# A change to a kernel

A Trainium2 kernel in raw Bass. Each change is traced through the code before it is run; then its result is given, and at the end why.

## The inputs

From the reference program:

~~~python
kernel_name = 'mk_seq_preln_d1_jaxref_r8_d914cf'
_drawn_inputs = setup_inputs
def setup_inputs(seed: int=0):
    np.random.seed(seed)
    _w = jnp.asarray
    def _L0_attn_setup():
        import jax, jax.numpy as jnp
        import numpy as np
        N_HEADS = 16
        HEAD_DIM = 64
        DIM = 128
        BATCH = 2
        SEQ = 256
        key = jax.random.key(seed)
        ks = jax.random.split(key, 6)
        hd = N_HEADS * HEAD_DIM
        scale_in = 1.0 / np.sqrt(DIM)
        scale_out = 1.0 / np.sqrt(hd)
        return {'x': jax.random.normal(ks[0], (BATCH, SEQ, DIM), dtype=jnp.float32), 'Wq': jax.random.normal(ks[1], (DIM, hd), dtype=jnp.float32) * scale_in, 'Wk': jax.random.normal(ks[2], (DIM, hd), dtype=jnp.float32) * scale_in, 'Wv': jax.random.normal(ks[3], (DIM, hd), dtype=jnp.float32) * scale_in, 'Wo': jax.random.normal(ks[4], (hd, DIM), dtype=jnp.float32) * scale_out, 'bo': jnp.zeros((DIM,), dtype=jnp.float32)}
    _L0_attn_in = _L0_attn_setup()
    def _L0_ffn_setup():
        import jax, jax.numpy as jnp
        import numpy as np
        NUM_EXPERTS = 160
        TOP_K = 8
        ROUTED_SCALE = 2.5
        HIDDEN = 128
        INTER = 64
        key = jax.random.key(seed)
        ks = jax.random.split(key, 7)
        B, S = (1, 256)
        return {'hidden_states': jax.random.normal(ks[0], (B, S, HIDDEN), dtype=jnp.float32), 'router_w': jax.random.normal(ks[1], (NUM_EXPERTS, HIDDEN), dtype=jnp.float32) * 0.02, 'expert_bias': jnp.zeros((NUM_EXPERTS,), dtype=jnp.float32), 'w_gate': jax.random.normal(ks[2], (NUM_EXPERTS, INTER, HIDDEN), dtype=jnp.float32) * 0.02, 'w_down': jax.random.normal(ks[3], (NUM_EXPERTS, HIDDEN, INTER), dtype=jnp.float32) * 0.02, 'w_gate_shared': jax.random.normal(ks[4], (INTER, HIDDEN), dtype=jnp.float32) * 0.02, 'w_down_shared': jax.random.normal(ks[5], (HIDDEN, INTER), dtype=jnp.float32) * 0.02}
    _L0_ffn_in = _L0_ffn_setup()
    _d = {'L0_attn_x': _L0_attn_in['x'], 'L0_attn_Wq': _L0_attn_in['Wq'], 'L0_attn_Wk': _L0_attn_in['Wk'], 'L0_attn_Wv': _L0_attn_in['Wv'], 'L0_attn_Wo': _L0_attn_in['Wo'], 'L0_attn_bo': _L0_attn_in['bo'], 'L0_ffn_router_w': _L0_ffn_in['router_w'], 'L0_ffn_expert_bias': _L0_ffn_in['expert_bias'], 'L0_ffn_w_gate': _L0_ffn_in['w_gate'], 'L0_ffn_w_down': _L0_ffn_in['w_down'], 'L0_ffn_w_gate_shared': _L0_ffn_in['w_gate_shared'], 'L0_ffn_w_down_shared': _L0_ffn_in['w_down_shared']}
    _x0 = _d['L0_attn_x']
    _d['L0_attn_x'] = jax.random.normal(jax.random.fold_in(jax.random.key(seed), 1), (16, 256, 128), dtype=_x0.dtype)
    del _x0
    return _d
def setup_inputs(seed=0):
    import zlib
    import numpy as np
    out = dict(_drawn_inputs(seed))
    spreads = {'L0_attn_bo': (0.0, 0.1), 'L0_ffn_expert_bias': (0.0, 0.578)}
    factors = {'L0_ffn_router_w': 3.685,
     'L0_ffn_w_gate': 3.522,
     'L0_ffn_w_down': 3.508,
     'L0_ffn_w_gate_shared': 3.117,
     'L0_ffn_w_down_shared': 3.07}
    for name, (base, spread) in spreads.items():
        noise = np.random.default_rng([zlib.crc32(name.encode()), seed]).standard_normal(out[name].shape)
        drawn = base * np.exp(spread * noise) if base else spread * noise
        out[name] = jnp.asarray(drawn.astype(out[name].dtype))
    for name, factor in factors.items():
        out[name] = (out[name] * factor).astype(out[name].dtype)
    return out
~~~

## The kernel

This version passes the check below. Parts that the changes do not touch are left out, as marked.

~~~python
import concourse.bass as bass
from concourse import mybir
from contextlib import ExitStack
F32 = mybir.dt.float32
F32R = mybir.dt.float32r
BF16 = mybir.dt.bfloat16
I32 = mybir.dt.int32
U32 = mybir.dt.uint32
ALU = mybir.AluOpType
ACT = mybir.ActivationFunctionType
AX = mybir.AxisListType
P = 128
B, SEQ, D = 16, 256, 128
H, DH = 16, 64
G = H // 2
T = B * SEQ
NT = T // P
TB = SEQ // P
E, INTER, TOPK = 160, 64, 8
ROUTED_SCALE = 2.5
EPS = 1e-5
NSTEP = B * G
HB = 64
NBLK = T * TOPK // HB + 2 * E
GB = 8
RW = GB * HB // P
RING = 4
YR = 4
W_EARLY, W_LATE = 5, 4
ACT_EARLY, ACT_LATE = 7, 28
E_LATE = 20
SEQ_BLK = SEQ * TOPK // HB
SEALED = B - 2
FRESH = E + SEALED * SEQ_BLK
COMBINE_FROM = 10
STORE_LAG = 5
NGRP = NBLK // GB
CLEAR = NBLK * HB // 1024
CLEAR_A = 22
BC = -(-NBLK // P)
TURNS = NGRP // RING
assert NGRP % RING == 0 and (TURNS - COMBINE_FROM) % YR == 0 and NT % YR == 0
assert (E + 2 * SEQ_BLK) * HB <= CLEAR_A * 1024 and CLEAR % 2 == 0 and CLEAR_A % 2 == 0
TILES_BY = [3 * j // 2 for j in range(TURNS - COMBINE_FROM + 1)]
assert RING * COMBINE_FROM >= (E + SEQ_BLK) // GB + RING and TURNS - COMBINE_FROM == B and TILES_BY[-1] % YR == 0
LEAD, LATE_RANKS, LATE_TABLE = 4, 3, 33
TILES = [0, 2, 1, 3, 4, 6, 5, 7]
SCAT = [1, 2, 1, 2, 2, 3, 3, 2]
SCAT_G = 1
WIN = 3
MARK = 2.0 ** 22
HALF_UP = 0.5 - 0.5 / HB
WIN_LATE = FRESH // P
TABLE_A = 3
assert sum(SCAT) == TB * TOPK and FRESH % (RING * GB) == 0
assert NBLK == FRESH + E + 2 * SEQ_BLK and WIN_LATE + WIN >= BC and TABLE_A <= WIN_LATE
def build(nc, x, wq, wk, wv, wo, bo, rwT, ebias, wgd, wgsT, wdsT, out):
    slot_x = nc.dram_tensor("slot_x", [NBLK * HB, D], F32).ap()
    block_y = nc.dram_tensor("block_y", [NBLK * HB, D], F32).ap()
    ffn_xT = nc.dram_tensor("ffn_xT", [B * D, SEQ], F32).ap()
    with ExitStack() as ctx:
        def sb(name, shape, dt=F32, at=ctx):
            return at.enter_context(nc.sbuf_tensor(name, shape, dt))
        def sem(name):
            return ctx.enter_context(nc.semaphore(name))
        def wait(eng, s, value):
            if not isinstance(value, int) or value > 0:
                eng.wait_ge(s, value)
        def copied_by_dve(n):
            if not isinstance(n, int):
                return W_LATE
            if n == 0:
                return 0
            return W_EARLY if n < ACT_EARLY else GB if n < ACT_LATE else W_LATE
        def act_copies(n):
            if not isinstance(n, int):
                return n - (ACT_LATE - ACT_EARLY)
            return min(n, ACT_EARLY) if n < ACT_LATE else n - (ACT_LATE - ACT_EARLY)
        held = {}
        def wait_apart(eng, s, value):
            if isinstance(value, int):
                wait(eng, s, value)
            else:
                eng.reg_mov(held[eng], value)
                eng.wait_ge(consts, 5)
                eng.wait_ge(s, held[eng])
# ... lines 87 to 99 left out
        with actx:
            def sa(name, shape, dt=F32):
                return sb(name, shape, dt, actx)
# ... lines 103 to 110 left out
            newest = sa("newest", [P, E])
            xn2T = sa("xn2T", [D, SEQ])
            z_sb = sa("z_sb", [P, TB, E])
            repl = sa("repl", [P, TB, E])
# ... lines 115 to 151 left out
            v_sb = sa("v_sb", [P, 2, TB, 2, P])
            p_sb = sa("p_sb", [P, 2, 2, TB, SEQ])
            pT_sb = sa("pT_sb", [P, 2, 2, TB, SEQ])
            oT_sb = sa("oT_sb", [P, 2, SEQ])
            negmax = sa("negmax", [P, 2, 2, TB])
            rowsum = sa("rowsum", [P, 2, 2, TB])
# ... lines 158 to 161 left out
            rs1 = sa("rs1", [P, TB])
            qk_sb = sa("qk_sb", [P, 2, 2, SEQ])
            xn1 = sa("xn1", [P, TB, D])
            xnT_hi = sa("xnT_hi", [D, SEQ], F32R)
            xnT_lo = sa("xnT_lo", [D, SEQ], F32R)
            wq_hi = sa("wq_hi", [D, H * DH], F32R)
            wq_lo = sa("wq_lo", [D, H * DH], F32R)
# ... lines 169 to 176 left out
        yg = sb("yg", [P, YR, TOPK, D])
        acc = sb("acc", [P, YR, D])
        xbT = sb("xbT", [D, 2, RW, P])
        h_b = sb("h_b", [P, 2, GB // 2, HB])
        y_b = sb("y_b", [P, 2, RW, D])
        w_b = sb("w_b", [P, RING, GB, INTER + D])
        xb = sb("xb", [P, RING, RW, D])
        blk_i = sb("blk_i", [P, NBLK], I32)
        tok_idx = sb("tok_idx", [P, 2, YR, TOPK], U32)
        w_all = sb("w_all", [P, E, INTER + D])
        xs = xn2_src[:].rearrange("p i d -> p (i d)")
        hs = x_res[0:INTER, NT:NT + TB, :].rearrange("p i d -> p (i d)")
        def bank(name, n=1, c=ctx):
            return c.enter_context(nc.psum_tensor(name, [P, n, 512], F32))
        psS = bank("psS", 2)
        psT = bank("psT", 2)
        psY = bank("psY")
        psVM = bank("psVM")
        psO = bank("psO")
        psA = bank("psA")
        consts = sem("consts")
        s = {}
        for name in """x0_in x_in wq_in wk_in wv_in c_in we_in zfill_a zfill_b yfill w_hi_ok w_lo_ok
                ln1_st ln1_ag ln1_ve ln1_rs ln1_xn xt_ps xt_hi xt_lo
                yq_ps qk_ok v_ps v_ok s_ps nm_ok p_ok ri_ok pn_ok pna_ok pnd_ok t_ps pt0_ok pt1_ok o_ps ot_ok ao_ps
                xb_ok x1_ok ln2_st ln2_ag ln2_ve ln2_rs ln2_xn x2t_ps x2t_ok x2_st xs_in seal_ok lg_ps z_ok ez_ok den_ok
                pr_ok top_ok rep_ok mask_ok rk_ps d_ok s8_ok su_ok xs_ok eo_ok ti_ok eq_ok eqw_ok
                wc_ok wi_ok wn_ok we_ok wr_ok scat scat_l
                b_ps b_dve b_pool tab_ok new_ok scan_ok fn_ok sh_ok mv_ok dq_ok pl_ok nw_ok st_ok bw_ok ow_ok le_ok fr_ok fx_ok
                be_ok pa_ok pb_ok pab_ok pcd_ok pc_ok pd_ok po_ok
                w_cp wa_cp xt2_ps xt2_ok g_ps h_ok y_ps y_ok
                idx_cp sh_ps hs_ok sho_ps shared_ok yw_ok y4_ok y2_ok ys_ok acc_ok""".split():
            s[name] = sem(name)
        ld = [sem(f"load{i}") for i in range(RING)]
        sty = [sem(f"store_y{i}") for i in range(2)]
        gat = [sem(f"gather{i}") for i in range(YR)]
        sto = [sem(f"store_out{i}") for i in range(YR)]
        def experts_of(eng, n, first=0, count=GB):
            _, chosen = nc.values_load_multi_w_load_instructions(
                blk_i[0:1, bass.ds(n * GB + first, count)], [eng.engine], min_val=0, max_val=E - 1,
                skip_runtime_bounds_check_because="the table holds min(expert, E - 1) of experts from 0")
            return chosen
        def live(b, g, lag, last=NSTEP):
            return not isinstance(b, int) or 0 <= G * b + g - lag < last
        def seq(b, lag):
            return not isinstance(b, int) or 0 <= b - lag < B
        def is_last(b, lag):
            return isinstance(b, int) and b - lag == B - 1
        def sequences(eng, body):
            body(0)
            body(1)
            body(2)
            body(3)
            with eng.Fori(4, B) as b:
                body(b)
            body(B)
            body(B + 1)
            body(B + 2)
        def heads(m, k):
            return m[:, k // 2 * 8 + k % 2:k // 2 * 8 + 8:2, :]
        def probs_transposed(eng, copy, h, g, u):
            wait(eng, s["t_ps"], 2 * u + h + 1)
            wait(eng, s["o_ps"], u - 1)
            copy(pT_sb[:, (g - 3) % 2, h].rearrange("p a t -> p (a t)"), psT[:, h, :]).then_inc(s[f"pt{h}_ok"], 1)
        block = ctx.enter_context(nc.Block())
        @block.sync
        def _(sp):
# ... lines 244 to 257 left out
            def cleared(rows, c, n):
                v = rows.rearrange("(c p k) d -> p c (k d)", p=P, k=8)
                return v[:, bass.ds(c, n), :], zero[:, :].unsqueeze(1).broadcast_to([P, n, 8 * D])
# ... lines 261 to 274 left out
            sp.wait_ge(s["v_ps"], G // 2 * B)
            sp.wait_ge(s["xt_lo"], B + 1)
            for i in range(E_LATE // 10):
                sp.dma_start(w_all[:, 10 * i:10 * i + 10], wgd[:, 10 * i:10 * i + 10]).then_inc(s["we_in"], 16)
# ... lines 279 to 281 left out
            def load_group(it, r, first):
                n = RING * it + r
                if not first:
                    sp.wait_ge(s["xt2_ps"], n - RING + 1)
                sp.dma_start(xb[:, r].rearrange("p k d -> p (k d)"),
                             xv[bass.ds(n, 1)].rearrange("o p f -> (o p) f")).then_inc(ld[r], 16)
            def store_y(n, par):
                sp.wait_ge(s["y_ok"], n + 1)
                sp.dma_start(yv[bass.ds(n, 1)].rearrange("o p f -> (o p) f"),
                             y_b[:, par].rearrange("p k d -> p (k d)")).then_inc(sty[par], 16)
            def turn(it, chunk=None):
                for r in range(RING):
                    load_group(it, r, False)
                    store_y(RING * it + (r - STORE_LAG), (r - STORE_LAG) % 2)
                if chunk is not None:
                    wait(sp, s["sh_ps"], chunk)
                    sp.dma_start(xs, xT[chunk]).then_inc(s["xs_in"], 16)
            xT = ffn_xT.rearrange("(b p) t -> b p t", p=D)
            ov = out.rearrange("b s d -> (b s) d").rearrange("(n p) d -> n p d", p=P)
            def store_out(n, r):
                sp.wait_ge(s["acc_ok"], n + 1)
                sp.dma_start(ov[bass.ds(n, 1)].rearrange("o p d -> (o p) d"), acc[:, r, :]).then_inc(sto[r], 16)
# ... lines 304 to 331 left out
        def _(pe):
            def split_product(dst, wsl, xsl, last):
                for n, (a, c) in enumerate(((0, 0), (0, 1), (1, 0))):
                    m = pe.matmul(dst, wsl[a], xsl[c], start=(n == 0), stop=(n == 2))
                if last is not None:
                    m.then_inc(last, 1)
            def scores(par):
                for qt in range(TB):
                    for h in range(2):
                        r = slice(h * DH, (h + 1) * DH)
                        m = pe.matmul(psS[:, h, qt * SEQ:(qt + 1) * SEQ], qk_sb[r, par, 0, qt * P:(qt + 1) * P],
                                      qk_sb[r, par, 1, :], start=True, stop=True)
                        if qt == TB - 1:
                            m.then_inc(s["s_ps"], 1)
            def body(b, steps=G):
                for g in range(steps):
                    step = G * b + g
                    if live(b, g, 0):
                        if g == 0:
                            wait(pe, s["xt_hi"], b + 1)
                            wait(pe, s["xt_lo"], b + 1)
                        wait(pe, s["qk_ok"], step)
                        cols = slice(g * P, (g + 1) * P)
                        for i, (hi, lo) in enumerate(((wq_hi, wq_lo), (wk_hi, wk_lo))):
                            split_product(psY[:, 0, i * SEQ:(i + 1) * SEQ], (hi[:, cols], lo[:, cols]),
                                          (xnT_hi[:], xnT_lo[:]), s["yq_ps"] if i == 1 else None)
                    if live(b, g, 3):
                        u = step - 3
                        for h in range(2):
# ... lines 361 to 363 left out
                            for qt in range(TB):
                                for kt in range(TB):
                                    m = pe.transpose(psT[:, h, kt * SEQ + qt * P:kt * SEQ + (qt + 1) * P],
                                                     p_sb[:, (g - 3) % 2, h, qt, kt * P:(kt + 1) * P], ident[:])
                            m.then_inc(s["t_ps"], 1)
                    if live(b, g, 4):
                        u = step - 4
                        wait(pe, s["ot_ok"], u + 1)
# ... lines 372 to 385 left out
                    if g == 1 and isinstance(b, int) and b == B:
                        pe.wait_ge(s["be_ok"], SEALED)
                        pe.wait_ge(s["qk_ok"], NSTEP)
                        table(psY[:, 0, :], 0, TABLE_A)
                    if g == 4 and seq(b, 1):
                        values_read(b, 2)
                        ffn_transposes(b)
                    if g == 6 and seq(b, 1):
                        values_read(b, 3)
                        logits(b)
                    if g == 6 and live(b, g, 0):
                        wait(pe, s["ot_ok"], step - 3)
                        input_transpose(b + 1)
                    if live(b, g, 1):
                        u = step - 1
                        wait(pe, s["qk_ok"], u + 1)
                        wait(pe, s["p_ok"], 4 * u)
                        scores((g - 1) % 2)
                    if live(b, g, 3):
                        u = step - 3
                        wait(pe, s["pt0_ok"], u + 1)
                        wait(pe, s["pt1_ok"], u + 1)
                        wait(pe, s["ot_ok"], u)
                        if g == 7 and live(b, g, 0):
                            wait(pe, s["xt_lo"], b + 2)
                        for kt in range(TB):
                            for h in range(2):
                                m = pe.matmul(psO[h * DH:(h + 1) * DH, 0, 0:SEQ],
                                              v_sb[:, (g - 3) // 2 % 2, kt, (g - 3) % 2, h * DH:(h + 1) * DH],
                                              pT_sb[:, (g - 3) % 2, h, kt, :], start=(kt == 0), stop=(kt == TB - 1))
                        m.then_inc(s["o_ps"], 1)
                    if g % 2 == 0 and live(b, g, 0):
                        values(b, g)
            def values(b, g):
                wait(pe, s["v_ok"], G // 2 * b + g // 2)
                if g == 0 and seq(b, 2):
                    wait(pe, s["d_ok"], b - 1)
                if g == 4 and seq(b, 1):
                    wait(pe, s["x2t_ok"], b)
                if g == 6 and seq(b, 1):
                    wait(pe, s["z_ok"], b)
                for i in range(TB):
                    r = slice(i * P, (i + 1) * P)
                    c = slice(g * P, (g + 2) * P)
                    split_product(psVM[:, 0, i * 2 * P:(i + 1) * 2 * P], (xnT_hi[:, r], xnT_lo[:, r]),
                                  (wv_hi[:, c], wv_lo[:, c]), s["v_ps"] if i == TB - 1 else None)
            def values_read(b, n):
                wait(pe, s["v_ok"], min(G // 2 * b + n, G // 2 * B) if isinstance(b, int) else G // 2 * b + n)
            def ffn_transposes(b):
                wait(pe, s["ln2_xn"], TB * b)
                for i in range(TB):
                    m = pe.transpose(psVM[:, 0, i * P:(i + 1) * P], xn2[:, i, :], ident[:])
                m.then_inc(s["x2t_ps"], 1)
            def logits(b):
                wait(pe, s["x2t_ok"], b)
                for i in range(TB):
                    m = pe.matmul(psVM[:, 0, i * E:(i + 1) * E], xn2T[:, i * P:(i + 1) * P], rw_sb[:],
                                  start=True, stop=True)
                m.then_inc(s["lg_ps"], 1)
            def ranks(ps):
                for i in range(TB):
                    o = ps[:, i * E:(i + 1) * E]
                    m = pe.matmul(o, tri[:], mask[:, i, :], start=True, stop=(i == 0))
                    for j in range(i):
                        m = pe.matmul(o, ones_bf[:], mask[:, j, :], start=False, stop=(j == i - 1))
                o = ps[:, TB * E:(TB + 1) * E]
                for j in range(TB):
                    m = pe.matmul(o, ones_bf[:], mask[:, j, :], start=(j == 0), stop=(j == TB - 1))
                m.then_inc(s["rk_ps"], 1)
            def table(ps, c0, c1):
                for c in range(c0, c1):
                    n = min(P, NBLK - c * P)
                    m = pe.matmul(ps[:, (c - c0) * P:(c - c0) * P + n], blk_e[:, c:c + 1].broadcast_to([P, P]), ident[:, 0:n],
                                  start=True, stop=True)
                m.then_inc(s["b_ps"], 1)
            def input_transpose(b):
                wait(pe, s["ln1_xn"], TB * (b + 1))
                for i in range(TB):
                    m = pe.transpose(psO[:, 0, SEQ + i * P:SEQ + (i + 1) * P], xn1[:, i, :], ident[:])
                m.then_inc(s["xt_ps"], 1)
            held[pe] = pe.alloc_register("pe_wait")
            pe.wait_ge(consts, 5)
# ... lines 468 to 475 left out
            def shared_hidden(n):
                pe.wait_ge(s["xs_in"], 16 * (n + 1))
                pe.matmul(psT[0:INTER, 1, 0:SEQ], wgs_sb[:], xs, start=True, stop=True).then_inc(s["sh_ps"], 1)
            def shared_out(n):
                for i in range(TB):
                    m = pe.matmul(psT[:, 0, i * P:(i + 1) * P], hs[:, i * P:(i + 1) * P], wds_sb[:], start=True, stop=True)
                m.then_inc(s["sho_ps"], 1)
            hidden = h_b[:].rearrange("p a k t -> p a (k t)")
            def hidden_place(i):
                c = i % 2 + 2 * (i // 4)
                return slice(i // 2 % 2 * INTER, (i // 2 % 2 + 1) * INTER), slice(c * HB, (c + 1) * HB)
            def transposes(it, r, n):
                par = r % 2
                pe.wait_ge(ld[r], 16 * (it + 1))
                wait(pe, s["xt2_ok"], n - 1)
                for i in range(RW):
                    m = pe.transpose(psT[:, par, i * P:(i + 1) * P], xb[:, r, i, :], ident[:])
                m.then_inc(s["xt2_ps"], 1)
            def gates(r, n, share=True):
                par = r % 2
                pe.wait_ge(s["xt2_ok"], n + 1)
                wait(pe, s["w_cp"], n)
                if share and copied_by_dve(n) < GB:
                    pe.wait_ge(s["wa_cp"], act_copies(n) + 1)
                wait(pe, s["h_ok"], n - 1)
                for i in TILES:
                    half, cols = hidden_place(i)
                    m = pe.matmul(psS[half, par, cols], w_b[:, RING - 1 - r, i, 0:INTER],
                                  xbT[:, par, :, i * P // GB:(i + 1) * P // GB], start=True, stop=True)
                m.then_inc(s["g_ps"], 1)
            def downs(r, n):
                par = r % 2
                ps = ((psY, psVM), (psO, psA))[par]
                wait_apart(pe, s["y_ok"], n - 1)
                wait_apart(pe, s["h_ok"], n + 1)
                for i in TILES:
                    half, cols = hidden_place(i)
                    m = pe.matmul(ps[i // 2 % 2][i % 2 * HB:(i % 2 + 1) * HB, 0, i // 4 * D:(i // 4 + 1) * D],
                                  hidden[half, par, cols], w_b[half, RING - 1 - r, i, INTER:], start=True, stop=True)
                m.then_inc(s["y_ps"], 1)
# ... lines 516 to 571 left out
        def _(act):
# ... lines 573 to 578 left out
            def body(b, steps=G):
                for g in range(steps):
                    step = G * b + g
                    if live(b, g, 0):
                        wait(act, s["yq_ps"], step + 1)
                        wait(act, s["s_ps"], 2 * (step - 1))
                        act.copy(qk_sb[:, g % 2].rearrange("p a t -> p (a t)"), psY[:, 0, :]).then_inc(s["qk_ok"], 1)
                    if live(b, g, 3):
                        for h in range(2):
                            probs_transposed(act, act.copy, h, g, step - 3)
                    if g % 2 == 1 and live(b, g, 0):
                        wait(act, s["v_ps"], G // 2 * b + g // 2 + 1)
                        wait(act, s["o_ps"], step - 3)
                        act.copy(v_sb[:, g // 2 % 2].rearrange("p t a d -> p (t a d)"), psVM[:, 0, :]).then_inc(s["v_ok"], 1)
                    if g == 4 and seq(b, 1):
                        ffn_input(b)
                    if live(b, g, 2):
                        u = step - 2
                        wait(act, s["ri_ok"], u + 1)
                        pq = p_sb[:, (g - 2) % 2, 1, 1, :]
                        act.activation(pq, pq, ACT.Copy, scale=rinv[:, (g - 2) % 2, 1, 1:2]).then_inc(s["pna_ok"], 1)
                    if live(b, g, 1):
                        u = step - 1
                        wait(act, s["t_ps"], 2 * u - 2)
                        wait(act, s["ri_ok"], u - 1)
                        for h in range(2):
                            wait(act, s["nm_ok"], 2 * u + h + 1)
                            for qt in range(TB):
                                act.activation(p_sb[:, (g - 1) % 2, h, qt, :], psS[:, h, qt * SEQ:(qt + 1) * SEQ], ACT.Exp,
                                               bias=negmax[:, (g - 1) % 2, h, qt:qt + 1], scale=1.0,
                                               accum_out=rowsum[:, (g - 1) % 2, h, qt:qt + 1]).then_inc(s["p_ok"], 1)
# ... lines 610 to 613 left out
            def ffn_input(b):
                wait(act, s["x2t_ps"], b)
                wait(act, s["lg_ps"], b - 1)
                wait(act, s["x2_st"], 16 * (b - 1))
                act.copy(xn2T[:], psVM[:, 0, 0:SEQ]).then_inc(s["x2t_ok"], 1)
            def keep_input(b):
                wait(act, s["x2t_ok"], b)
                act.dma_start(ffn_xT.rearrange("(b p) t -> b p t", p=D)[bass.ds(b - 1, 1)].rearrange("o p t -> (o p) t"),
                              xn2T[:]).then_inc(s["x2_st"], 16)
            def exponentials(b):
                wait(act, s["z_ok"], b)
                act.activation(z_sb[:], z_sb[:], ACT.Exp, scale=-1.0).then_inc(s["ez_ok"], 1)
# ... lines 626 to 630 left out
            def shared(n):
                act.wait_ge(s["sh_ps"], n + 1)
                wait(act, s["sho_ps"], n)
                act.activation(hs, psT[0:INTER, 1, 0:SEQ], ACT.Silu).then_inc(s["hs_ok"], 1)
            def evac(r, n):
                par = r % 2
                act.wait_ge(s["xt2_ps"], n + 1)
                wait(act, s["g_ps"], n - 1)
                act.copy(xbT[:, par].rearrange("p a t -> p (a t)"), psT[:, par, :]).then_inc(s["xt2_ok"], 1)
            def silu(r, n):
                par = r % 2
                act.wait_ge(s["g_ps"], n + 1)
                wait(act, s["y_ps"], n - 1)
                act.activation(h_b[:, par].rearrange("p k t -> p (k t)"), psS[:, par, 0:GB // 2 * HB],
                               ACT.Silu).then_inc(s["h_ok"], 1)
            def outputs(r, n, first):
                par = r % 2
                act.wait_ge(s["y_ps"], n + 1)
                if not first:
                    act.wait_ge(sty[par], 8 * (n - par))
                for k in range(2):
                    m = act.copy(y_b[:, par, k::2, :], ((psY, psVM), (psO, psA))[par][k][:, 0, 0:RW // 2 * D].rearrange("p (a d) -> p a d", d=D))
                m.then_inc(s["y_ok"], 1)
            def weights_of(r, n):
                first = copied_by_dve(n)
                for i, e in enumerate(experts_of(act, n, first, GB - first), first):
                    m = act.copy(w_b[:, RING - 1 - r, i, :], w_all[:, bass.ds(e, 1), :].rearrange("p o i -> p (o i)"))
                m.then_inc(s["wa_cp"], 1)
# ... lines 659 to 700 left out
        def _(pool):
# ... lines 702 to 711 left out
            def inverse_deviation(b, which, mv, ve, rs):
                wait_apart(pool, s[which + "_ag"], b + 1)
                pool.tensor_scalar(ve[:], mv[:, :, 1], EPS, 1.0, ALU.add, ALU.mult).then_inc(s[which + "_ve"], 1)
                wait(pool, s[which + "_ve"], b + 1)
                pool.tensor_tensor(rs[:], ve[:], half[:], ALU.pow).then_inc(s[which + "_rs"], 1)
# ... lines 717 to 730 left out
            def body(b):
                for g in range(G):
                    step = G * b + g
                    if live(b, g, 2):
                        u = step - 2
                        wait_apart(pool, s["ri_ok"], u + 1)
# ... lines 737 to 740 left out
                    if g == 1 and seq(b, 2) and not is_last(b, 2):
                        wait_apart(pool, s["ln2_xn"], TB * (b - 1))
                        wait_apart(pool, s["scat"], 16 * TB * TOPK * (b - 2))
                        pool.tensor_scalar(xn2_src[:], xn2[:], 1.0, 1.0, ALU.mult, ALU.mult).then_inc(s["xs_ok"], 1)
                    if g == 2 and live(b, g, 0):
                        if isinstance(b, int) and b == 0:
                            pool.wait_ge(s["c_in"], 16 * (4 + 2 * TB))
                        wait(pool, s["ln1_xn"], TB * (b + 1))
                        xr = x_res[:, bass.ds(b * TB, TB), :]
                        pool.tensor_tensor(xr, xr, bo_sb[:], ALU.add).then_inc(s["xb_ok"], 1)
                    if g == 3 and seq(b, 1):
                        inverse_deviation(b - 1, "ln2", mv2, ve2, rs2)
                    scatter(b, g)
                    if g == 4 and live(b, g, 0):
                        inverse_deviation(b + 1, "ln1", mv1, ve1, rs1)
            def scatter(b, g):
                k = (g - SCAT_G) % G
                lag = 2 if g >= SCAT_G else 3
                if k < len(SCAT) and seq(b, lag):
                    last = is_last(b, lag)
                    if k == 0:
# ... lines 762 to 767 left out
                    late = isinstance(b, int) and b - lag >= SEALED
                    k0 = sum(SCAT[:k])
                    for n in range(k0, k0 + SCAT[k]):
                        i, j = n // TOPK, n % TOPK
                        pool.indirect_dma_start(slot_x, bass.IndirectOffsetOnAxis(ap=slot_u[:, int(last), i, j:j + 1], axis=0),
# ... lines 773 to 778 left out
            def slots_of(n, par):
                pool.tensor_copy(tok_idx[:, par], pos_u[:, bass.ds(n, YR), :]).then_inc(s["idx_cp"], 1)
# ... lines 781 to 793 left out
            def gathers(q, par, last):
                for r in range(YR):
                    gather(YR * q + r, YR // TB * q + r // TB, par, r)
                    if r == YR - 1 and not last:
                        slots_of(YR * q + YR, 1 - par)
                if not last:
                    wait_apart(pool, s["idx_cp"], q + 2)
# ... lines 801 to 805 left out
                for par in range(2):
                    gathers(2 * i + par, par, False)
            gathers(NT // YR - 2, 0, False)
            gathers(NT // YR - 1, 1, True)
        @block.vector
        def _(dve):
            def ln_stats(b, which, st, mv):
                if which == "ln2":
                    wait_apart(dve, s["x1_ok"], b + 1)
                for i in range(TB):
                    src = x_res[:, bass.ds(b * TB + i, 1), :].rearrange("p o d -> p (o d)")
                    m = dve.bn_stats(st[:, i, :], src)
                m.then_inc(s[which + "_st"], 1)
                wait_apart(dve, s[which + "_st"], b + 1)
                for i in range(TB):
                    m = dve.bn_aggr(mv[:, i, :], st[:, i, :])
                m.then_inc(s[which + "_ag"], 1)
            def ln_apply(b, which, dst, mv, rs):
                wait(dve, s[which + "_rs"], b + 1)
                for i in range(TB):
                    src = x_res[:, bass.ds(b * TB + i, 1), :].rearrange("p o d -> p (o d)")
                    dve.tensor_scalar(dst[:, i, :], src, mv[:, i, 0:1], rs[:, i:i + 1], ALU.subtract,
                                      ALU.mult).then_inc(s[which + "_xn"], 1)
            def input_split(b):
                wait(dve, s["xt_ps"], b + 1)
                wait(dve, s["v_ps"], G // 2 * b)
                wait(dve, s["yq_ps"], G * b)
                dve.tensor_copy(xnT_hi[:], psO[:, 0, SEQ:2 * SEQ]).then_inc(s["xt_hi"], 1)
                wait(dve, s["xt_hi"], b + 1)
                dve.tensor_tensor(xnT_lo[:], psO[:, 0, SEQ:2 * SEQ], xnT_hi[:].bitcast(F32), ALU.subtract).then_inc(s["xt_lo"], 1)
            held[dve] = dve.alloc_register("dve_wait")
            dve.wait_ge(s["x0_in"], 16)
            ln_stats(0, "ln1", st1, mv1)
            ln_apply(0, "ln1", xn1, mv1, rs1)
            input_split(0)
            dve.wait_ge(s["w_hi_ok"], 1)
            dve.scalar_tensor_tensor(out=wq_lo[:], in0=wq_sb[:], scalar=DH ** -0.5, in1=wq_hi[:].bitcast(F32), op0=ALU.mult,
                                     op1=ALU.subtract).then_inc(s["w_lo_ok"], 1)
            dve.wait_ge(s["w_hi_ok"], 2)
            dve.tensor_tensor(wk_lo[:], wk_sb[:], wk_hi[:].bitcast(F32), ALU.subtract).then_inc(s["w_lo_ok"], 1)
            dve.wait_ge(s["w_hi_ok"], 3)
            dve.tensor_tensor(wv_lo[:], wv_sb[:], wv_hi[:].bitcast(F32), ALU.subtract).then_inc(s["w_lo_ok"], 1)
            dve.wait_ge(consts, 5)
            dve.wait_ge(s["b_pool"], 10)
            dve.tensor_copy(blk_num[:], blk_num_i[:]).then_inc(s["b_dve"], 1)
            dve.wait_ge(s["b_dve"], 1)
            def biased(b):
                wait(dve, s["lg_ps"], b)
                wait(dve, s["den_ok"], b - 1)
                dve.tensor_tensor(z_sb[:], psVM[:, 0, 0:TB * E].rearrange("p (i e) -> p i e", i=TB), eb_sb[:],
                                  ALU.add).then_inc(s["z_ok"], 1)
            def best(b):
                n = b
                wait(dve, s["ez_ok"], n)
                wait(dve, s["ti_ok"], n - 1)
                dve.tensor_scalar(score[:], z_sb[:], -1.0, -1.0, ALU.mult, ALU.add).then_inc(s["den_ok"], 1)
                wait_apart(dve, s["den_ok"], n)
                for i in range(TB):
                    m = dve.max(top_s[:, i, :], score[:, i, :])
                m.then_inc(s["top_ok"], 1)
            def choose(b):
                n = b
                wait_apart(dve, s["top_ok"], n)
                for i in range(TB):
                    m = dve.match_replace(repl[:, i, :], top_s[:, i, :], score[:, i, :], 0.0)
                m.then_inc(s["rep_ok"], 1)
                wait(dve, s["rep_ok"], n)
                wait(dve, s["rk_ps"], n - 1)
                dve.tensor_tensor(mask[:], score[:], repl[:], ALU.not_equal).then_inc(s["mask_ok"], 1)
            def row(t, n):
                return t[:].unsqueeze(1).broadcast_to([P, n, E])
            def seal():
                dve.wait_ge(s["st_ok"], 3 * SEALED)
                dve.tensor_scalar(room[:], ones_row[:], -HALF_UP, None, ALU.mult).then_inc(s["seal_ok"], 1)
                dve.tensor_scalar(n_taken[:], ones_row[:, 0:1], float(FRESH), None, ALU.mult).then_inc(s["seal_ok"], 1)
            def distances(b, ps):
                n = b - 1
                wait(dve, s["rk_ps"], n)
                wait(dve, s["st_ok"], 3 * (n - 1))
                if isinstance(b, int) and b == SEALED + 2:
                    dve.wait_ge(s["seal_ok"], 2)
                dve.scalar_tensor_tensor(out=d[:], in0=ps[:, 0:(TB + 1) * E].rearrange("p (i e) -> p i e", i=TB + 1),
                                         scalar=1.0 / HB, in1=row(room, TB + 1), op0=ALU.mult,
                                         op1=ALU.subtract).then_inc(s["d_ok"], 1)
            def new_blocks(b):
                n = b - 1
                wait(dve, s["d_ok"], n)
                dve.tensor_scalar(nb_new[:], d[:, TB, :], 1.5 * 2.0 ** 23, -1.5 * 2.0 ** 23, ALU.add, ALU.add).then_inc(s["new_ok"], 1)
                dve.tensor_tensor(placed[:], d[:, 0:TB, :], row(last_blk, TB), ALU.add).then_inc(s["dq_ok"], 1)
                wait(dve, s["new_ok"], n)
                dve.tensor_tensor_scan(taken[:], ones_row[:], nb_new[:], n_taken[:, 0:1], ALU.mult, ALU.add).then_inc(s["scan_ok"], 1)
                wait(dve, s["scan_ok"], n)
                dve.tensor_tensor(first_new[:], taken[:], nb_new[:], ALU.subtract).then_inc(s["fn_ok"], 1)
            def slot_numbers(b):
                n = b - 1
                wait(dve, s["fn_ok"], n)
                dve.tensor_tensor(shift[:], first_new[:], last_blk[:], ALU.subtract).then_inc(s["sh_ok"], 1)
                wait(dve, s["sh_ok"], n)
                dve.scalar_tensor_tensor(out=moved[:], in0=d[:, 0:TB, :], scalar=MARK / HB + HALF_UP, in1=row(shift, TB),
                                         op0=ALU.is_ge, op1=ALU.mult).then_inc(s["mv_ok"], 1)
                dve.tensor_tensor(room[:], nb_new[:], d[:, TB, :], ALU.subtract).then_inc(s["st_ok"], 1)
                wait(dve, s["mv_ok"], n)
                wait(dve, s["dq_ok"], n)
                dve.tensor_tensor(placed[:], placed[:], moved[:], ALU.add).then_inc(s["pl_ok"], 1)
            def best_slots(b):
                n = b - 1
                wait_apart(dve, s["pl_ok"], n)
                for i in range(TB):
                    m = dve.max(slot8[:, i, :], placed[:, i, :])
                m.then_inc(s["s8_ok"], 1)
                wait(dve, s["s8_ok"], n)
                if not is_last(b, 2):
                    wait(dve, s["scat"], 16 * TB * TOPK * (b - 2))
                dve.tensor_scalar(slot_u[:, int(is_last(b, 2))], slot8[:], -(MARK / HB + HALF_UP), float(HB), ALU.add, ALU.mult).then_inc(s["su_ok"], 1)
            def new_state(b):
                n = b - 1
                dve.scalar_tensor_tensor(out=newest[:], in0=nb_new[:], scalar=0.5, in1=taken[:], op0=ALU.is_gt,
                                         op1=ALU.mult).then_inc(s["nw_ok"], 1)
                wait(dve, s["nw_ok"], n)
                dve.tensor_tensor(last_blk[:], last_blk[:], newest[:], ALU.max).then_inc(s["st_ok"], 1)
                dve.tensor_copy(n_taken[:], taken[:, E - 1:E]).then_inc(s["st_ok"], 1)
            def chosen(b):
                n = b - 1
                for i in range(TB):
                    m = dve.max_index(e_of[:, i, :], slot8[:, i, :], placed[:, i, :])
                m.then_inc(s["eo_ok"], 1)
            def output_rows(b):
                n = b - 1
                slot = slot_u[:, int(is_last(b, 2))]
                wait(dve, s["su_ok"], n)
                dve.tensor_scalar(row_a[:], slot, 3, 6, ALU.bitwise_and, ALU.logical_shift_left).then_inc(s["pa_ok"], 1)
                dve.tensor_scalar(row_b[:], slot, 7, 3, ALU.logical_shift_right, ALU.bitwise_and).then_inc(s["pb_ok"], 1)
                dve.tensor_scalar(row_c[:], slot, 2, 256, ALU.logical_shift_left, ALU.bitwise_and).then_inc(s["pc_ok"], 1)
                dve.tensor_scalar(row_d[:], slot, 0xFE3C, None, ALU.bitwise_and).then_inc(s["pd_ok"], 1)
                wait(dve, s["pa_ok"], n)
                wait(dve, s["pb_ok"], n)
                dve.tensor_tensor(row_a[:], row_a[:], row_b[:], ALU.bitwise_or).then_inc(s["pab_ok"], 1)
                wait(dve, s["pc_ok"], n)
                wait(dve, s["pd_ok"], n)
                dve.tensor_tensor(row_c[:], row_c[:], row_d[:], ALU.bitwise_or).then_inc(s["pcd_ok"], 1)
                wait(dve, s["pab_ok"], n)
                wait(dve, s["pcd_ok"], n)
                dve.tensor_tensor(pos_u[:, bass.ds((b - 2) * TB, TB), :], row_a[:], row_c[:], ALU.bitwise_or).then_inc(s["po_ok"], 1)
            def best_places(b):
                for i in range(TB):
                    m = dve.max_index(top_i[:, i, :], top_s[:, i, :], score[:, i, :])
                m.then_inc(s["ti_ok"], 1)
            def blocks(b):
                n = b - 1
                late = isinstance(b, int) and b - 2 >= SEALED
                first = bass.ds(WIN_LATE if late else (b - 2) // 4, WIN)
                dve.tensor_copy(blk_w[:], blk_num[:, first]).then_inc(s["bw_ok"], 1)
                wait(dve, s["be_ok"], n - 1)
                dve.tensor_copy(old_w[:], blk_e[:, first]).then_inc(s["ow_ok"], 1)
                wait(dve, s["bw_ok"], n)
                for c in range(WIN):
                    m = dve.tensor_scalar(le[:, c, :], taken[:], blk_w[:, c:c + 1], None, ALU.is_le, ALU.add,
                                          accum_out=found[:, c:c + 1])
                m.then_inc(s["le_ok"], 1)
                wait(dve, s["ow_ok"], n)
                dve.tensor_scalar(free[:], old_w[:], E - 0.5, None, ALU.is_gt).then_inc(s["fr_ok"], 1)
                wait(dve, s["fr_ok"], n)
                wait(dve, s["le_ok"], n)
                dve.scalar_tensor_tensor(out=fix[:], in0=found[:], scalar=-float(E), in1=free[:], op0=ALU.add,
                                         op1=ALU.mult).then_inc(s["fx_ok"], 1)
                wait(dve, s["fx_ok"], n)
                dve.tensor_tensor(blk_e[:, first], old_w[:], fix[:], ALU.add).then_inc(s["be_ok"], 1)
            def inverses(b):
                dve.reciprocal(top_w[:], top_s[:]).then_inc(s["pr_ok"], 1)
# ... lines 975 to 995 left out
            def table(ps, c0, c1):
                cols = slice(c0 * P, min(c1 * P, NBLK))
                dve.tensor_scalar(blk_i[:, cols], ps[:, 0:cols.stop - cols.start], float(E - 1), None,
                                  ALU.min).then_inc(s["tab_ok"], 1)
            def ffn_norm(b):
                wait(dve, s["x2t_ps"], b - 1)
                wait(dve, s["xs_ok"], b - 1)
                ln_apply(b - 1, "ln2", xn2, mv2, rs2)
            def body(b, steps=G):
                for g in range(steps):
                    step = G * b + g
                    if g == 4 and seq(b, 1):
                        ffn_norm(b)
                    if live(b, g, 2):
                        u = step - 2
                        wait(dve, s["p_ok"], 4 * u + 4)
                        wait(dve, s["pn_ok"], 2 * u - 2)
                        wait(dve, s["pna_ok"], u - 1)
                        dve.reciprocal(rinv[:, (g - 2) % 2], rowsum[:, (g - 2) % 2]).then_inc(s["ri_ok"], 1)
                        wait(dve, s["ri_ok"], u + 1)
                        pq = p_sb[:, (g - 2) % 2, 0, 0, :]
                        dve.tensor_scalar(pq, pq, rinv[:, (g - 2) % 2, 0, 0:1], None, ALU.mult).then_inc(s["pnd_ok"], 1)
                    if g == 7 and live(b, g, 0):
                        input_split(b + 1)
                    if seq(b, 2):
                        if g == 0:
                            if isinstance(b, int) and b == SEALED + 2:
                                seal()
                            distances(b, psVM[:, 0, :])
                        if g == 1:
                            slot_numbers(b)
                            if isinstance(b, int) and b == B:
                                dve.wait_ge(s["b_ps"], 1)
                                table(psY[:, 0, :], 0, TABLE_A)
                        if g == 2:
                            new_state(b)
                            chosen(b)
                        if g == 5:
                            inverses(b)
                            weights(b)
                    if seq(b, 1):
                        if g == 3:
                            wait(dve, s["ao_ps"], G * b)
                            wait(dve, s["xb_ok"], b)
                            xr = x_res[:, bass.ds((b - 1) * TB, TB), :]
                            dve.tensor_tensor(xr, psA[:, 0, 0:SEQ].rearrange("p (i d) -> p i d", i=TB), xr, ALU.add).then_inc(s["x1_ok"], 1)
                            ln_stats(b - 1, "ln2", st2, mv2)
                        if g == 6:
                            if isinstance(b, int) and b == 1:
                                dve.wait_ge(s["c_in"], 16 * (4 + 2 * TB))
                            biased(b)
                        if g == 7:
                            best(b)
                    if g == 4 and live(b, g, 0):
                        if isinstance(b, int) and b == 0:
                            dve.wait_ge(s["x_in"], 16)
                        ln_stats(b + 1, "ln1", st1, mv1)
                    if g == 5 and live(b, g, 0):
                        wait(dve, s["xt_ps"], b + 1)
                        ln_apply(b + 1, "ln1", xn1, mv1, rs1)
                    if live(b, g, 1):
                        u = step - 1
                        wait(dve, s["p_ok"], 4 * u - 4)
                        for h in range(2):
                            wait(dve, s["s_ps"], 2 * u + h + 1)
                            dve.tensor_reduce(negmax[:, (g - 1) % 2, h, :], psS[:, h, :].rearrange("p (i k) -> p i k", i=TB),
                                              AX.X, ALU.max, negate=True).then_inc(s["nm_ok"], 1)
                    if live(b, g, 3):
                        u = step - 3
                        wait(dve, s["o_ps"], u + 1)
                        wait(dve, s["ao_ps"], u - 1)
                        dve.tensor_copy(oT_sb[:, (g - 3) % 2, :], psO[:, 0, 0:SEQ]).then_inc(s["ot_ok"], 1)
                    if seq(b, 2):
                        if g == 0:
                            new_blocks(b)
                        if g == 1:
                            best_slots(b)
                        if g == 2:
                            best_places(b)
                        if g == 4:
                            blocks(b)
                        if g == 6:
                            output_rows(b)
                    if g == 7 and seq(b, 1):
                        choose(b)
            for b in range(4):
                body(b)
            with dve.Fori(4, B) as b:
                body(b)
            body(B, 4)
            def shared(n):
                dve.wait_ge(s["sho_ps"], n + 1)
                xr = x_res[:, bass.ds(TB * n, TB), :]
                dve.tensor_tensor(xr, psT[:, 0, 0:SEQ].rearrange("p (i d) -> p i d", i=TB), xr, ALU.add).then_inc(s["shared_ok"], 1)
            def weights_of(r, n, first, share=True):
                chosen_experts = experts_of(dve, n, 0, copied_by_dve(n) if share else GB)
                if not first:
                    dve.wait_ge(s["y_ps"], n - RING + 1)
                for i, e in enumerate(chosen_experts):
                    m = dve.tensor_copy(w_b[:, RING - 1 - r, i, :], w_all[:, bass.ds(e, 1), :].rearrange("p o i -> p (o i)"))
                m.then_inc(s["w_cp"], 1)
            def combine(n, q, r):
                dve.wait_ge(gat[r], 16 * TOPK * (q + 1))
                w = wE_res[:, bass.ds(n, 1), :].rearrange("p o k -> p (o k)").unsqueeze(2).broadcast_to([P, TOPK, D])
                dve.tensor_tensor(yg[:, r], yg[:, r], w, ALU.mult).then_inc(s["yw_ok"], 1)
                dve.wait_ge(s["yw_ok"], n + 1)
                dve.tensor_tensor(yg[:, r, 0:4], yg[:, r, 0:4], yg[:, r, 4:8], ALU.add).then_inc(s["y4_ok"], 1)
# ... lines 1103 to 1111 left out
            def turn(it, chunk=None, share=True):
                for r in range(RING):
                    weights_of(r, RING * it + r, False, share)
                    if r == 2 and chunk is not None:
                        shared(chunk)
            def group(n):
                weights_of(n % RING, n, n < RING)
# ... lines 1119 to 1166 left out
_OUTS = [((B, SEQ, D), "float32")]
def kernel(**inputs):
# ... lines 1169 to 1173 left out
    given = {
        "x": pre["x"], "Wq": pre["Wq"], "Wk": pre["Wk"], "Wv": pre["Wv"], "Wo": pre["Wo"], "bo": pre["bo"],
        "rwT": pre["router_w"].T, "ebias": pre["expert_bias"],
        "wgd": _np.concatenate([pre["w_gate"].transpose(2, 0, 1),
                                _np.tile(pre["w_down"].transpose(2, 0, 1), (2, 1, 1))], axis=2),
# ... lines 1179 to 1182 left out
    for name, a in given.items():
        a = _np.ascontiguousarray(a)
        arrays[f"in_{name}_dram"] = a
        args.append(nc.dram_tensor(f"in_{name}_dram", a.shape, _mybir.dt.from_np(a.dtype), kind="ExternalInput").ap())
    for i, (shape, dtype) in enumerate(_OUTS):
        dt = _mybir.dt.from_np(_np.dtype(dtype))
        args.append(nc.dram_tensor(f"out_{i}_dram", shape, dt, kind="ExternalOutput").ap())
# ... lines 1190 to 1193 left out
~~~

## The check

Each version is built for the chip and then run in the instruction-level simulator with its race detector on. The run must end, and the outputs must be finite and agree with the reference within bounds. A version can fail by a data race, a semaphore race, a deadlock, NaN or inf, wrong values, a read of memory that it has not written, or a refusal by the build. The simulator fills memory that was never written with NaN and refuses most reads of bytes that still belong to an earlier tile.

## Change 1, to the kernel above

~~~diff
--- before.py
+++ after.py
@@ -45,7 +45,7 @@
 assert RING * COMBINE_FROM >= (E + SEQ_BLK) // GB + RING and TURNS - COMBINE_FROM == B and TILES_BY[-1] % YR == 0
 LEAD, LATE_RANKS, LATE_TABLE = 4, 3, 33
 TILES = [0, 2, 1, 3, 4, 6, 5, 7]
-SCAT = [1, 2, 1, 2, 2, 3, 3, 2]
+SCAT = [1, 2, 1, 2, 2, 3, 2, 3]
 SCAT_G = 1
 WIN = 3
 MARK = 2.0 ** 22
@@ -197,7 +197,7 @@
         consts = sem("consts")
         s = {}
         for name in """x0_in x_in wq_in wk_in wv_in c_in we_in zfill_a zfill_b yfill w_hi_ok w_lo_ok
-                ln1_st ln1_ag ln1_ve ln1_rs ln1_xn xt_ps xt_hi xt_lo
+                ln1_st ln1_ag ln1_ve ln1_rs ln1_xn xt_ps xt_st xt_hi xt_lo
                 yq_ps qk_ok v_ps v_ok s_ps nm_ok p_ok ri_ok pn_ok pna_ok pnd_ok t_ps pt0_ok pt1_ok o_ps ot_ok ao_ps
                 xb_ok x1_ok ln2_st ln2_ag ln2_ve ln2_rs ln2_xn x2t_ps x2t_ok x2_st xs_in seal_ok lg_ps z_ok ez_ok den_ok
                 pr_ok top_ok rep_ok mask_ok rk_ps d_ok s8_ok su_ok xs_ok eo_ok ti_ok eq_ok eqw_ok
@@ -407,7 +407,7 @@
                         wait(pe, s["pt1_ok"], u + 1)
                         wait(pe, s["ot_ok"], u)
                         if g == 7 and live(b, g, 0):
-                            wait(pe, s["xt_lo"], b + 2)
+                            wait(pe, s["xt_st"], b + 1)
                         for kt in range(TB):
                             for h in range(2):
                                 m = pe.matmul(psO[h * DH:(h + 1) * DH, 0, 0:SEQ],
@@ -826,18 +826,21 @@
                     src = x_res[:, bass.ds(b * TB + i, 1), :].rearrange("p o d -> p (o d)")
                     dve.tensor_scalar(dst[:, i, :], src, mv[:, i, 0:1], rs[:, i:i + 1], ALU.subtract,
                                       ALU.mult).then_inc(s[which + "_xn"], 1)
-            def input_split(b):
+            def input_kept(b):
                 wait(dve, s["xt_ps"], b + 1)
+                dve.tensor_copy(xn1[:].rearrange("p i d -> p (i d)"), psO[:, 0, SEQ:2 * SEQ]).then_inc(s["xt_st"], 1)
+            def input_split(b, turned):
                 wait(dve, s["v_ps"], G // 2 * b)
                 wait(dve, s["yq_ps"], G * b)
-                dve.tensor_copy(xnT_hi[:], psO[:, 0, SEQ:2 * SEQ]).then_inc(s["xt_hi"], 1)
+                dve.tensor_copy(xnT_hi[:], turned).then_inc(s["xt_hi"], 1)
                 wait(dve, s["xt_hi"], b + 1)
-                dve.tensor_tensor(xnT_lo[:], psO[:, 0, SEQ:2 * SEQ], xnT_hi[:].bitcast(F32), ALU.subtract).then_inc(s["xt_lo"], 1)
+                dve.tensor_tensor(xnT_lo[:], turned, xnT_hi[:].bitcast(F32), ALU.subtract).then_inc(s["xt_lo"], 1)
             held[dve] = dve.alloc_register("dve_wait")
             dve.wait_ge(s["x0_in"], 16)
             ln_stats(0, "ln1", st1, mv1)
             ln_apply(0, "ln1", xn1, mv1, rs1)
-            input_split(0)
+            dve.wait_ge(s["xt_ps"], 1)
+            input_split(0, psO[:, 0, SEQ:2 * SEQ])
             dve.wait_ge(s["w_hi_ok"], 1)
             dve.scalar_tensor_tensor(out=wq_lo[:], in0=wq_sb[:], scalar=DH ** -0.5, in1=wq_hi[:].bitcast(F32), op0=ALU.mult,
                                      op1=ALU.subtract).then_inc(s["w_lo_ok"], 1)
@@ -1016,7 +1019,8 @@
                         pq = p_sb[:, (g - 2) % 2, 0, 0, :]
                         dve.tensor_scalar(pq, pq, rinv[:, (g - 2) % 2, 0, 0:1], None, ALU.mult).then_inc(s["pnd_ok"], 1)
                     if g == 7 and live(b, g, 0):
-                        input_split(b + 1)
+                        wait(dve, s["xt_st"], b + 1)
+                        input_split(b + 1, xn1[:].rearrange("p i d -> p (i d)"))
                     if seq(b, 2):
                         if g == 0:
                             if isinstance(b, int) and b == SEALED + 2:
@@ -1052,6 +1056,7 @@
                         ln_stats(b + 1, "ln1", st1, mv1)
                     if g == 5 and live(b, g, 0):
                         wait(dve, s["xt_ps"], b + 1)
+                        wait(dve, s["xt_lo"], b + 1)
                         ln_apply(b + 1, "ln1", xn1, mv1, rs1)
                     if live(b, g, 1):
                         u = step - 1
@@ -1074,8 +1079,10 @@
                             best_places(b)
                         if g == 4:
                             blocks(b)
-                        if g == 6:
+                        if g == 5:
                             output_rows(b)
+                    if g == 6 and live(b, g, 0):
+                        input_kept(b + 1)
                     if g == 7 and seq(b, 1):
                         choose(b)
             for b in range(4):
~~~

### Trace

1. The hunks, in order.
 - `SCAT` ends `3, 2, 3` instead of `3, 3, 2`. This touches how many indirect DMAs Pool issues at k = 6 and k = 7, and the indices n, i, j.
 - A semaphore `xt_st` is added.
 - The PE wait at g == 7 before the psO products goes from `xt_lo` at b + 2 to `xt_st` at b + 1.
 - `input_kept(b)` is new: a DVE copy from psO[:, 0, 256:512] into `xn1`. `input_split` now takes its source as an argument. The first call reads psO, after an explicit `xt_ps` wait.
 - At g == 7 DVE waits `xt_st` and splits from `xn1`.
 - At g == 5 `xt_lo` at b + 1 is waited before `ln_apply` writes `xn1`.
 - `output_rows` moves from g == 6 to g == 5, and `input_kept(b + 1)` goes at the end of g == 6.

2. Scatter counts. The sum 1+2+1+2+2+3+2+3 is 16 = TB * TOPK, so the assert holds. `k0 = sum(SCAT[:k])` gives 11 for k = 6 and 13 for k = 7. k = 6 covers n = 11, 12 and k = 7 covers n = 13, 14, 15, so every n from 0 to 15 is issued once. k = 7 runs at g = 0 with lag 3. The last sequence, b - 3 = 15, needs b = 18 = B + 2, and `sequences` has `body(B + 2)`.

3. Does one more DMA at g = 0 upset a `scat` wait? At g = 1 of body b, Pool waits `16 * TB * TOPK * (b - 2)`, all the scatters of sequences before b - 2. The g = 0 group of that body belongs to b - 3 and is issued just before. `best_slots(b)` waits for the same total before overwriting `slot_u`. Totals are unchanged, and no printed wait names a partial count inside a sequence. The body of the issue loop is partly left out. Nothing printed there depends on the split.

4. Semaphore space. The name list holds 118 entries including `xt_st`. `consts`, 4 loads, 2 store_y, 4 gathers and 4 store_out bring it to 133. The Trainium skill's overview gives 256 per NeuronCore, of which some are reserved, so the addition likely fits.

5. `xt_ps` values. `input_transpose(0)` in the PE preamble is the only possible source of the first increment; that call is left out, but the previous `input_split(0)` already waited for 1. Body b then raises the count to b + 2. `input_kept(b + 1)` waits `xt_ps` at (b + 1) + 1 = b + 2. For b = 0 that is 2, for b = 7 it is 9, for b = 15 it is 17. All agree with the increments.

6. Does DVE read the psO bank at g == 6 while PE writes it? On PE, g == 6 issues `input_transpose(b + 1)`, then scores, then the value products into psO[.., 0:SEQ], which end with `o_ps`. The `xt_ps` wait alone would let the copy overlap those products, in the same bank and quadrants. The PSUM page of the Trainium skill calls any two engines on one bank × quadrant a collision, disjoint columns included. On DVE, however, the block `if live(b, g, 3)` stands before `input_kept` and does `wait(dve, s["o_ps"], u + 1)` for u = step - 3, exactly the g == 6 products. For b = 0, u = 3 and the wait is for 4. When the copy starts, the bank is idle, so the placement after that block closes the question.

7. Does the next PE write of psO wait for the copy? PE's remaining g == 6 work is `values`, into psVM. At g == 7 come the yq products (psY), transposes (psT), scores (psS), and then the psO products behind `wait(pe, s["xt_st"], b + 1)`. `xt_st` has one increment per body: 1 after body 0, 8 after body 7, 16 after body 15. PE waits 1, 8 and 16. The copy that must be finished is precisely the b + 1-th. Later psO writes and the next `input_transpose` follow on PE behind this wait. For the first split, which still reads psO directly, PE waits `xt_hi` and `xt_lo` at 1 at b = 0, g = 0, before its first psO product at g = 3.

8. Is anything else still using `xn1` when the copy writes it? `ln_apply(b + 1, "ln1", xn1, ...)` wrote it at g == 5, and PE waits `ln1_xn` at TB * (b + 2) before transposing. Those transposes complete before `xt_ps` reaches b + 2. Both the read-then-write and the write-then-write orders are carried by that chain. The printed Pool code reads `ln1_xn` only to guard `x_res`.

9. Contents and shape. `xn1` is [128, 2, 128] fp32, which flattens to [128, 256]; the psO slice is [128, 256] fp32. The copy is exact, so the high and low parts are computed from the same numbers. The new operand is a DVE SBUF read. In `tensor_tensor` both inputs, `xn1` and `xnT_hi`, start at partition 0, hence in one quadrant. One PSUM input in the copy is legal for VectorE.

10. Read after write on one engine. VectorE's page in the Trainium skill warns that the pipeline drain does not make this safe. At g == 7, `wait(dve, s["xt_st"], b + 1)` stands before the split: 1 at b = 0, 16 at b = 15, the value reached by the increment of the same body. The split's low part waits `xt_hi` before reading `xnT_hi`, as the printed function still does.

11. Overwriting `xn1` in the next body. The split of body b reads it twice. `ln_apply` at g == 5 of body b + 1 is preceded by `wait(dve, s["xt_lo"], (b + 1) + 1)`. `xt_lo` is 1 after the initial split and b + 2 after body b, so the wait is met by earlier DVE instructions and cannot block. The high read is included, since the low instruction waited for `xt_hi`. In body 0 the wait is 1, from the initial split.

12. Does PE lose an order by no longer waiting `xt_lo` at g == 7? The consumers of `xnT_hi` and `xnT_lo` in body b + 1 begin with `wait(pe, s["xt_hi"], b + 1)` and the matching `xt_lo`, at that body's own b. The values products at g = 0 come after these waits. The split itself waits `v_ps` 4 * (b + 1) and `yq_ps` 8 * (b + 1), so the last readers in body b are done.

13. Can the waits form a cycle? DVE at g == 6 needs PE's g == 6 transposes, logits and products. PE at g == 7 needs `xt_st` from DVE's g == 6. DVE at g == 7 needs `yq_ps` 8 * (b + 1), issued by PE at the start of its g == 7, before its `xt_st` wait. Nothing in DVE's g == 6 waits for PE's g == 7.

14. The handover of memory. SP loads experts 0 to 19 of `w_all` after `v_ps` and `xt_lo` at B + 1 = 17. Some of `w_all` may cover `xn1`, in the closed scope. `input_split(16)` in body 15 gives the 17th `xt_lo`, and by then both reads of `xn1` are finished and the `xt_st` copy is ordered before them. The new last user is covered by the same wait.

15. `output_rows` at g == 5. It reads `slot_u` after `su_ok` at b - 1, incremented in g == 1 of the same body, and writes `pos_u` for b - 2. The next `slot_u` write is in the following body. Its inner waits (`pa_ok`, `pb_ok`, and so on) count per call and are unchanged. `body(B, 4)` never reached g == 5 or g == 6, so its last uses lie in the tail, which is left out. `weights` is left out but for its call; it is issued before the moved call, and no printed line ties the row scratch to it.

16. Forecast. No fault emerges from the traced lines. The riskiest new access is DVE's read of the psO bank at g == 6. It is closed before by `wait(dve, s["o_ps"], u + 1)` and after by PE's `wait(pe, s["xt_st"], b + 1)`. The remaining doubt lies in aliases or calls in left-out lines. A pass is expected.

Verdict before the run: it passes the check (chance of passing: 90 in 100).

### Result

The version passed the check. It also gave the right result on a Trainium2 chip.

## Why change 1 passed

A near version failed with a data race:

~~~text
PsumBankConflict: PSUM bank conflict (core 0): PE WRITE(psO) and the earlier DVE READ(psO) both use PSUM bank 6, partitions 0-31, and nothing orders them: the earlier instruction is DVE instruction #48 and engine PE is only synchronized with DVE instructions through #44.
Prior Instruction I-7491 : DVE TensorTensor wait:S[xt_hi]>=2 out=[dt.float32r@xnT_lo_set:[[256, 128], [1, 256]]] in=[dt.float32@psO_set+256:[[512, 128], [1, 256]], dt.float32@xnT_hi_set:[[256, 128], [1, 256]]] op=AluOpType.subtract  update:S[xt_lo]++1
[cut]
~~~

From that version to this one (the hunks that bear on the fault; 2 others are left out):

~~~diff
--- before.py
+++ after.py
@@ -198,5 +198,5 @@
         s = {}
         for name in """x0_in x_in wq_in wk_in wv_in c_in we_in zfill_a zfill_b yfill w_hi_ok w_lo_ok
-                ln1_st ln1_ag ln1_ve ln1_rs ln1_xn xt_ps xt_hi xt_lo
+                ln1_st ln1_ag ln1_ve ln1_rs ln1_xn xt_ps xt_st xt_hi xt_lo
                 yq_ps qk_ok v_ps v_ok s_ps nm_ok p_ok ri_ok pn_ok pna_ok pnd_ok t_ps pt0_ok pt1_ok o_ps ot_ok ao_ps
                 xb_ok x1_ok ln2_st ln2_ag ln2_ve ln2_rs ln2_xn x2t_ps x2t_ok x2_st xs_in seal_ok lg_ps z_ok ez_ok den_ok
@@ -407,4 +407,6 @@
                         wait(pe, s["pt1_ok"], u + 1)
                         wait(pe, s["ot_ok"], u)
+                        if g == 7 and live(b, g, 0):
+                            wait(pe, s["xt_st"], b + 1)
                         for kt in range(TB):
                             for h in range(2):
@@ -825,16 +827,19 @@
                     dve.tensor_scalar(dst[:, i, :], src, mv[:, i, 0:1], rs[:, i:i + 1], ALU.subtract,
                                       ALU.mult).then_inc(s[which + "_xn"], 1)
-            def input_split(b):
+            def input_kept(b):
                 wait(dve, s["xt_ps"], b + 1)
+                dve.tensor_copy(xn1[:].rearrange("p i d -> p (i d)"), psO[:, 0, SEQ:2 * SEQ]).then_inc(s["xt_st"], 1)
+            def input_split(b, turned):
                 wait(dve, s["v_ps"], G // 2 * b)
                 wait(dve, s["yq_ps"], G * b)
-                dve.tensor_copy(xnT_hi[:], psO[:, 0, SEQ:2 * SEQ]).then_inc(s["xt_hi"], 1)
+                dve.tensor_copy(xnT_hi[:], turned).then_inc(s["xt_hi"], 1)
                 wait(dve, s["xt_hi"], b + 1)
-                dve.tensor_tensor(xnT_lo[:], psO[:, 0, SEQ:2 * SEQ], xnT_hi[:].bitcast(F32), ALU.subtract).then_inc(s["xt_lo"], 1)
+                dve.tensor_tensor(xnT_lo[:], turned, xnT_hi[:].bitcast(F32), ALU.subtract).then_inc(s["xt_lo"], 1)
             held[dve] = dve.alloc_register("dve_wait")
             dve.wait_ge(s["x0_in"], 16)
             ln_stats(0, "ln1", st1, mv1)
             ln_apply(0, "ln1", xn1, mv1, rs1)
-            input_split(0)
+            dve.wait_ge(s["xt_ps"], 1)
+            input_split(0, psO[:, 0, SEQ:2 * SEQ])
             dve.wait_ge(s["w_hi_ok"], 1)
             dve.scalar_tensor_tensor(out=wq_lo[:], in0=wq_sb[:], scalar=DH ** -0.5, in1=wq_hi[:].bitcast(F32), op0=ALU.mult,
@@ -1015,5 +1020,6 @@
                         dve.tensor_scalar(pq, pq, rinv[:, (g - 2) % 2, 0, 0:1], None, ALU.mult).then_inc(s["pnd_ok"], 1)
                     if g == 7 and live(b, g, 0):
-                        input_split(b + 1)
+                        wait(dve, s["xt_st"], b + 1)
+                        input_split(b + 1, xn1[:].rearrange("p i d -> p (i d)"))
                     if seq(b, 2):
                         if g == 0:
@@ -1073,6 +1080,8 @@
                         if g == 4:
                             blocks(b)
-                        if g == 6:
+                        if g == 5:
                             output_rows(b)
+                    if g == 6 and live(b, g, 0):
+                        input_kept(b + 1)
                     if g == 7 and seq(b, 1):
                         choose(b)
~~~

The change moves the last read of the transposed input in psO. The riskiest pair is that read in DVE and PE's next products into `psO[h * DH:(h + 1) * DH, 0, 0:SEQ]`, which use the same bank and quadrants.

Now `input_kept(b + 1)` copies psO[:, 0, SEQ:2 * SEQ] to `xn1` at g == 6. It follows the block with `wait(dve, s["o_ps"], u + 1)`, so the g == 6 products are over. PE's g == 7 products wait for `xt_st` at b + 1, reached only by that copy: 1 in body 0, 16 in body 15.

The near version split straight from psO at DVE g == 7 and had no g == 7 wait on PE. PE's `ot_ok` at u = 4 in body 0 covers DVE only through its g == 6 copy. The message names the result: DVE's subtract, waiting `xt_hi` >= 2 and reading `psO_set+256`, unordered with a PE write. The printed kernel before the change also split from psO, protected by `wait(pe, s["xt_lo"], b + 2)`.

The rule, from the PSUM skill page and the message, is that two engines on one bank × quadrant must be ordered, disjoint columns included. The later read of `xn1` is closed by `wait(dve, s["xt_st"], b + 1)`, and its overwrite by `wait(dve, s["xt_lo"], b + 1)`.

The trace in hindsight. The forecast was right. Steps 6 and 7 decided it: the `o_ps` wait before the copy and the `xt_st` wait on PE after it. The recount agrees: 118 names and 133 semaphores, `k0` of 11 and 13, `xt_ps` 2 and 17, `xt_st` 1 and 16, `xt_lo` 17. Step 14 guesses that `w_all` may cover `xn1`. Steps 3, 5 and 15 rest partly on left-out lines (the scatter loop, the first `input_transpose`, the tail and `weights`). The pass settles those doubts for the simulator, and the separate chip run gave the right result.

To carry over. When the last read of a PSUM bank moves to another place or into a copy, check that the other engine's next write to that bank is ordered after exactly that read, as by a wait for its semaphore, and that the read itself waits for the writes just before it, even at disjoint columns.
